# A change to a kernel

A Trainium2 kernel in raw Bass. Each change is traced through the code before it is run; then its result is given, and at the end why.

## The inputs

From the reference program:

~~~python
kernel_name = 'mk_dlrm_tower_d1_rec_r8_261d0f'
~~~

The reference program's inputs, by name, type and shape:

~~~text
dense_ctx: float32 [512, 16]
ids: int32 [512, 40]
tbl_0: float32 [125000, 16]
tbl_1: float32 [1250, 16]
tbl_2: float32 [125000, 16]
tbl_3: float32 [1250, 16]
tbl_4: float32 [125000, 16]
tbl_5: float32 [1250, 16]
tbl_6: float32 [1000, 16]
tbl_7: float32 [125000, 16]
tbl_8: float32 [1250, 16]
tbl_9: float32 [1000, 16]
tbl_10: float32 [1000, 16]
tbl_11: float32 [1000, 16]
tbl_12: float32 [12500, 16]
tbl_13: float32 [1250, 16]
tbl_14: float32 [1000, 16]
tbl_15: float32 [1000, 16]
tbl_16: float32 [1250, 16]
tbl_17: float32 [1000, 16]
tbl_18: float32 [125000, 16]
tbl_19: float32 [1250, 16]
tbl_20: float32 [1250, 16]
tbl_21: float32 [125000, 16]
tbl_22: float32 [125000, 16]
tbl_23: float32 [125000, 16]
tbl_24: float32 [1000, 16]
tbl_25: float32 [1250, 16]
tbl_26: float32 [12500, 16]
tbl_27: float32 [125000, 16]
tbl_28: float32 [1250, 16]
tbl_29: float32 [1250, 16]
tbl_30: float32 [12500, 16]
tbl_31: float32 [125000, 16]
tbl_32: float32 [1000, 16]
tbl_33: float32 [1250, 16]
tbl_34: float32 [1000, 16]
tbl_35: float32 [1000, 16]
tbl_36: float32 [125000, 16]
tbl_37: float32 [125000, 16]
tbl_38: float32 [1250, 16]
tbl_39: float32 [125000, 16]
W_top1: float32 [400, 512]
b_top1: float32 [512]
W_top2: float32 [512, 256]
b_top2: float32 [256]
W_top3: float32 [256, 1]
L0_rec_k0: float32 [128, 40, 40]
L0_rec_k1: float32 [128, 128, 40]
L0_rec_k2: float32 [128, 128, 40]
~~~

## The kernel

This version passes the check below.

~~~python
from contextlib import ExitStack
import concourse.bass as bass
from concourse import mybir
F32 = mybir.dt.float32
F32R = mybir.dt.float32r
BF16 = mybir.dt.bfloat16
I32 = mybir.dt.int32
ALU = mybir.AluOpType
ACT = mybir.ActivationFunctionType
AX = mybir.AxisListType
B = 512
M = 40
D = 16
H = 128
DENSE = 16
N1, N2 = 512, 256
P = 128
TILES = B // P
CH = 512
CHUNKS = D * P // CH
GB = P // D
NG = CH // P
TG = NG * CHUNKS
DT = 8
PARTS = 3
XK = PARTS * M
SHIFTS = M // 2 + 1
S_IN = P // M
KP = S_IN * M
K1B = SHIFTS // S_IN
P1_RING = 4
R = 4
BLOCKS = M // R
SLOTS = NG * BLOCKS
TSLOTS = CHUNKS * SLOTS
SHARE_GATHERING, SHARE_REST = "YZYZYZYZYZ", "ZYZYZZYZYZ"
GATHERING = 8
GATHER_AT = [m * 5 // 2 for m in range(M)]
BLK_BANKS = 4
TMP_RING = 4
ACC = 2
AT_U1, AT_PICK = 1, 8
AT_V = [3 + 4 * i for i in range(K1B)]
MM_LAG = 4
AT_X1 = 36
AT_G = 5
AT_FINAL = 3
AT_TURN = (36, 39)
AT_SPLIT = 26
AT_L3 = 26
L3_STEP = 5
AT_L3_END = AT_L3 + M // L3_STEP
FIRST = 32
WARM = 30
LAG = 2 * GB
BASE = 64
def share(k):
    return (SHARE_GATHERING if k % TSLOTS < GATHERING * BLOCKS else SHARE_REST)[k % BLOCKS]
def count(kind, k):
    if k < 0:
        return count(kind, k + TSLOTS) - count(kind, TSLOTS - 1)
    return sum(share(x) == kind for x in range(k + 1))
def adds(k):
    if k < 0:
        return adds(k + TSLOTS) - adds(TSLOTS - 1)
    return sum(share(x) == "Z" and not first_of(x) for x in range(k + 1))
def first_of(k):
    return share(k) not in [share(x) for x in range(k // BLOCKS * BLOCKS, k)]
NY, NZ, NADD = count("Y", TSLOTS - 1), count("Z", TSLOTS - 1), adds(TSLOTS - 1)
def misc_items(q, last):
    items = [(AT_G + BLOCKS * n, "G", n) for n in range(NG)]
    if not (last and q == CHUNKS - 1):
        items += [(AT_U1, "U1", 0), (AT_PICK, "PICK", 0)]
    if q == CHUNKS - 2 and not last:
        items += [(at, "T", i) for i, at in enumerate(AT_TURN)]
    return sorted(items)
MISC0 = 2
NMISC = sum(len(misc_items(q, False)) for q in range(CHUNKS))
assert NADD % TMP_RING == 0 and TSLOTS % BLK_BANKS == 0 and CHUNKS * K1B % P1_RING == 0
def misc_of(q, what, i, last):
    before = sum(len(misc_items(x, last)) for x in range(q))
    return before + [x[1:] for x in misc_items(q, last)].index((what, i))
def build(nc, t_):
    ctx = ExitStack()
    with ctx:
        def sb(name, shape, dt=F32):
            return ctx.enter_context(nc.sbuf_tensor(name, shape, dt))
        ids_now = sb("ids_now", [P, M], I32)
        emb = sb("emb", [P, M * D])
        rest = sb("rest", [P, D, M])
        parts = sb("parts", [P, D, XK], BF16)
        x0s = sb("x0s", [XK, CHUNKS * CH], BF16)
        x0t = sb("x0t", [P, 2, NG, M])
        u1 = sb("u1", [KP, CH])
        p1 = sb("p1", [KP, P1_RING, CH])
        x1h = sb("x1h", [H, 2, CH], F32R)
        x1l = sb("x1l", [H, 2, CH], F32R)
        acc = sb("acc", [P, 2, ACC + R, H])
        tmp_z = sb("tmp_z", [P, TMP_RING, R, H])
        x2t = sb("x2t", [P, 2, H])
        diag = sb("diag", [P, 2, GB, M + 1])
        mask = sb("mask", [P, GB])
        gsb = sb("gsb", [H, M + 1, P + LAG])
        k1h = sb("k1h", [H, M, H], F32R)
        k1l = sb("k1l", [H, M, H], F32R)
        k1raw = sb("k1raw", [H, M, H])
        k2w = sb("k2w", [H, M, H])
        k0w = sb("k0w", [KP, K1B, H])
        k0_turned = sb("k0_turned", [KP, K1B * H])
        rot = sb("rot", [XK, (K1B + 1) * KP], BF16)
        pick = sb("pick", [XK, M], BF16)
        ident_b = sb("ident_b", [P, P], BF16)
        ROT_N = (K1B + 1) * KP
        consts = sb("consts", [P, ROT_N + M + P])
        z1 = sb("z1", [P, B])
        z2 = sb("z2", [P, LAG + B])
        z3 = sb("z3", [P, LAG + B])
        dense = sb("dense", [DENSE, B])
        w1 = sb("w1", [P, 3, N1])
        w1d = sb("w1d", [DENSE, N1])
        w2 = sb("w2", [P, N1 // P, N2])
        w3 = sb("w3", [P, N2 // P])
        b1 = sb("b1", [P, N1 // P])
        b2 = sb("b2", [P, N2 // P])
        h1 = sb("h1", [P, N1 // P, B])
        h2 = sb("h2", [P, N2 // P, B])
        y = sb("y", [1, B])
        ps = ctx.enter_context(nc.psum_tensor("ps", [P, 8, CH], F32))
        ACC1, VB, MISC = 4, 5, 7
        L3_BANK = VB + 1
        H1_BANKS, H2_BANKS, Y_BANK = (ACC1, VB, VB + 1, 0), (1, 2), 3
        def sem(name):
            return ctx.enter_context(nc.semaphore(name))
        s_ids = sem("s_ids")
        s_const = sem("s_const")
        s_k0 = sem("s_k0")
        s_k1 = sem("s_k1")
        s_mask = sem("s_mask")
        s_tail = sem("s_tail")
        s_first = sem("s_first")
        s_gather = sem("s_gather")
        s_out = sem("s_out")
        s_sel = sem("s_sel")
        s_k1h = sem("s_k1h")
        s_k1l = sem("s_k1l")
        s_k0w = sem("s_k0w")
        s_zero = sem("s_zero")
        s_turned = sem("s_turned")
        s_x0s = sem("s_x0s")
        s_h1_ps, s_h1, s_h2_ps, s_h2, s_y_ps, s_y = (sem(x) for x in ("s_h1_ps", "s_h1", "s_h2_ps", "s_h2", "s_y_ps", "s_y"))
        s_part0 = sem("s_part0")
        s_rest = sem("s_rest")
        s_part1 = sem("s_part1")
        s_parts = sem("s_parts")
        s_misc = sem("s_misc")
        s_took = sem("s_took")
        s_v = sem("s_v")
        s_p1 = sem("s_p1")
        s_mm1 = sem("s_mm1")
        s_x1h = sem("s_x1h")
        s_x1l = sem("s_x1l")
        s_z1 = sem("s_z1")
        s_blk = sem("s_blk")
        s_y4 = sem("s_y4")
        s_z4 = sem("s_z4")
        s_add = sem("s_add")
        s_x2t = sem("s_x2t")
        s_diag = sem("s_diag")
        s_l3 = sem("s_l3")
        s_z3 = sem("s_z3")
        s_z2 = sem("s_z2")
        passed = sem("passed")
        def wait_alone(eng, s, value):
            eng.wait_ge(s, value)
            eng.sem_inc(passed, 1)
        def misc_count(t, q, what, i, last):
            return t * NMISC + (BASE + MISC0 + misc_of(q, what, i, last) + 1)
        def gathered(t):
            return t * (M * 16) + (M - FIRST) * 16
        def split_range(part):
            return (slice(0, FIRST), slice(FIRST, M), slice(0, M))[part]
        def tile_loop(eng, body):
            with eng.Fori(0, TILES - 1) as t:
                body(t, False)
            body(TILES - 1, True)
        block = ctx.enter_context(nc.Block())
        @block.sync
        def _(sp):
            def load(out, name, s):
                sp.dma_start(out, t_[name]).then_inc(s, 16)
            sp.dma_start(ids_now[:, :], t_["ids"][0:P, :]).then_inc(s_ids, 16)
            load(consts[:, :], "consts", s_const)
            load(k0w[:, :, :], "k0_straight", s_k0)
            load(k0_turned[:, :], "k0_turned", s_k0)
            load(mask[:, :], "mask", s_mask)
            load(k1raw[:, :, :], "k1", s_k1)
            load(k2w[:, :, :], "k2", s_tail)
            sp.dma_start(w1[:, :, :], t_["W_top1"][0:3 * P, :].rearrange("(k p) n -> p k n", p=P)
                         ).then_inc(s_tail, 16)
            sp.dma_start(w1d[:, :], t_["W_top1"][3 * P:3 * P + DENSE, :]).then_inc(s_tail, 16)
            sp.dma_start(w2[:, :, :], t_["W_top2"].rearrange("(k p) n -> p k n", p=P)).then_inc(s_tail, 16)
            load(w3[:, :], "w3", s_tail)
            load(b1[:, :], "b1", s_tail)
            load(b2[:, :], "b2", s_tail)
            load(dense[:, :], "dense", s_tail)
            sp.wait_ge(s_first, FIRST * 16)
            with sp.Fori(1, TILES) as t:
                sp.wait_ge(s_gather, t * (M * 16) - FIRST * 16)
                sp.dma_start(ids_now[:, :], t_["ids"][bass.ds(t * P, P), :]).then_inc(s_ids, 16)
            sp.wait_ge(s_y, 1)
            sp.dma_start(t_["out"], y[:, :]).then_inc(s_out, 16)
            sp.wait_ge(s_out, 16)
        @block.gpsimd
        def _(pool):
            pool.sem_inc(s_add, BASE)
            def gather(m, s):
                nc.gpsimd.indirect_dma_start(
                    emb[:, m * D:(m + 1) * D], None, t_[f"tbl_{m}"],
                    bass.IndirectOffsetOnAxis(ap=ids_now[:, m:m + 1], axis=0)).then_inc(s, 16)
            def tile(t, last):
                for k in range(TSLOTS):
                    if share(k) == "Z" and not first_of(k):
                        n = k // BLOCKS
                        wait_alone(pool, s_z4, t * NZ + (BASE + count("Z", k)))
                        wait_alone(pool, s_add, t * NADD + (BASE + adds(k) - 1))
                        nc.gpsimd.tensor_tensor(acc[:, n % 2, ACC:, :], acc[:, n % 2, ACC:, :],
                                                tmp_z[:, (adds(k) - 1) % TMP_RING, :, :],
                                                ALU.add).then_inc(s_add, 1)
                    if not last and k in GATHER_AT:
                        if k == 0:
                            wait_alone(pool, s_ids, (t + 2) * 16)
                            wait_alone(pool, s_rest, t + (BASE + 1))
                        gather(GATHER_AT.index(k), s_gather)
            pool.wait_ge(s_ids, 16)
            for m in range(M):
                gather(m, s_first if m < FIRST else s_gather)
            tile_loop(pool, tile)
        @block.scalar
        def _(act):
            for s in (s_took, s_x1h, s_z4, s_z2, s_z3):
                act.sem_inc(s, BASE)
            for s in (s_part0, s_part1):
                act.sem_inc(s, BASE - 1)
            act.wait_ge(s_const, 16)
            nc.scalar.copy(rot[:, :], consts[0:XK, 0:ROT_N])
            nc.scalar.copy(pick[:, :], consts[0:XK, ROT_N:ROT_N + M])
            nc.scalar.copy(ident_b[:, :], consts[:, ROT_N + M:ROT_N + M + P]).then_inc(s_sel, 1)
            act.wait_ge(s_k1, 16)
            for i in range(5):
                m = slice(i * M // 5, (i + 1) * M // 5)
                nc.scalar.copy(k1h[:, m, :], k1raw[:, m, :]).then_inc(s_k1h, 1)
            emb_dm = emb[:, :].rearrange("p (m d) -> p d m", m=M)
            x0_db = x0s[:, :].rearrange("p (b d) -> p d b", d=D)
            def split0(t, part=2):
                act.wait_ge(s_gather, gathered(t)) if part else act.wait_ge(s_first, FIRST * 16)
                m = split_range(part)
                nc.scalar.copy(parts[:, :, m], emb_dm[:, :, m]).then_inc(s_part0, 1)
            def split1(t, part=2):
                act.wait_ge(s_rest, t + (BASE + min(part, 1)))
                m = split_range(part)
                nc.scalar.copy(parts[:, :, M + m.start:M + m.stop], rest[:, :, m]).then_inc(s_part1, 1)
            def took_turned(i, bank, b, s):
                nc.scalar.copy(x0_db[:, i * DT:(i + 1) * DT, b],
                               ps[0:XK, bank, :].bitcast(BF16)[:, 0:DT * P].rearrange("p (d b) -> p d b", d=DT)[:, :, b]
                               ).then_inc(s, 1)
            def took_u1(c, value):
                wait_alone(act, s_p1, c * K1B + BASE)
                act.wait_ge(s_misc, value)
                nc.scalar.copy(u1[:, :], ps[0:KP, MISC, :]).then_inc(s_took, 1)
            def took_pick(slot, diag_value, value):
                wait_alone(act, s_diag, diag_value)
                act.wait_ge(s_misc, value)
                nc.scalar.copy(x0t[:, slot, :, :],
                               ps[:, MISC, 0:NG * M].rearrange("p (n m) -> p n m", m=M)).then_inc(s_took, 1)
            def contracted(place):
                nc.scalar.copy(gsb[:, :, place * GB:(place + 1) * GB].rearrange("p m b -> p b m"),
                               ps[:, MISC, 0:GB * (M + 1)].rearrange("p (b m) -> p b m", b=GB)).then_inc(s_took, 1)
            def lead_x1(c, slot):
                wait_alone(act, s_blk, (c - 1) * SLOTS + BASE)
                act.wait_ge(s_mm1, (c + 1) * K1B + BASE)
                nc.scalar.copy(x1h[:, slot, :], ps[:, ACC1, :]).then_inc(s_x1h, 1)
            def tile(t, last):
                for k in range(TSLOTS):
                    q, s = divmod(k, SLOTS)
                    c = t * CHUNKS + q
                    g, n, b = k // BLOCKS, s // BLOCKS, k % BLOCKS
                    if share(k) == "Z":
                        wait_alone(act, s_blk, t * TSLOTS + (BASE + k + 1))
                        if first_of(k):
                            wait_alone(act, s_x2t, t * TG + (BASE + g))
                            out = acc[:, g % 2, ACC:, :]
                        else:
                            wait_alone(act, s_add, t * NADD + (BASE + adds(k) - TMP_RING))
                            out = tmp_z[:, (adds(k) - 1) % TMP_RING, :, :]
                        for r in range(R):
                            m = R * b + r
                            last_ = nc.scalar.activation(out[:, r, :], ps[:, k % BLK_BANKS, r * H:(r + 1) * H],
                                                         ACT.Copy, scale=x0t[:, q % 2, n, m:m + 1])
                        last_.then_inc(s_z4, 1)
                    if q == CHUNKS - 2 and not last:
                        if s == AT_SPLIT:
                            split0(t + 1)
                        if s == AT_SPLIT + 4:
                            split1(t + 1)
                    if q == CHUNKS - 1 and s == AT_L3_END and not last:
                        act.wait_ge(s_l3, t + (BASE + 1))
                        nc.scalar.copy(z3[:, bass.ds(t * P, P)], ps[:, L3_BANK, 0:P]).then_inc(s_z3, 1)
                        nc.scalar.copy(z2[:, bass.ds(t * P, P)], gsb[:, M, 0:P]).then_inc(s_z2, 1)
                    if s == AT_X1 and not (last and q == CHUNKS - 1):
                        lead_x1(c + 1, (q + 1) % 2)
                    for at, what, i in misc_items(q, last):
                        if at != s:
                            continue
                        value = misc_count(t, q, what, i, last)
                        if what == "U1":
                            took_u1(c + 1, value)
                        if what == "PICK":
                            took_pick((q + 1) % 2, c * NG + BASE, value)
                        if what == "T":
                            act.wait_ge(s_misc, value)
                            took_turned(i, MISC, slice(0, P), s_took)
                        if what == "G":
                            wait_alone(act, s_z2, t + (BASE + (g == TG - 1 and not last)))
                            wait_alone(act, s_misc, value)
                            place = g + 1 if last else (g + 1) % TG
                            contracted(place)
            split0(0, 0)
            split1(0, 0)
            split0(0, 1)
            split1(0, 1)
            for i in range(D // DT):
                act.wait_ge(s_turned, i + 1)
                took_turned(i, i, slice(0, CH // D), s_x0s)
            took_u1(0, BASE + 1)
            took_pick(0, BASE, BASE + 2)
            for i in range(D // DT):
                took_turned(i, i, slice(CH // D, P), s_x0s)
            lead_x1(0, 0)
            tile_loop(act, tile)
            end = misc_count(TILES - 1, CHUNKS - 1, "G", NG - 1, True)
            act.wait_ge(s_misc, end + 1)
            contracted(TG + 1)
            act.wait_ge(s_took, end + 1)
            nc.scalar.copy(z2[:, (TILES - 1) * P:], gsb[:, M, :]).then_inc(s_z2, 1)
            act.wait_ge(s_misc, end + 2)
            nc.scalar.copy(z3[:, (TILES - 1) * P:], ps[:, MISC, 0:P + LAG]).then_inc(s_z3, 1)
            act.wait_ge(s_tail, 8 * 16)
            for i in range(N1 // P):
                act.wait_ge(s_h1_ps, i + 1)
                nc.scalar.activation(h1[:, i, :], ps[:, H1_BANKS[i], :], ACT.Relu, bias=b1[:, i:i + 1]).then_inc(s_h1, 1)
            for i in range(N2 // P):
                act.wait_ge(s_h2_ps, i + 1)
                nc.scalar.activation(h2[:, i, :], ps[:, H2_BANKS[i], :], ACT.Relu, bias=b2[:, i:i + 1]).then_inc(s_h2, 1)
            act.wait_ge(s_y_ps, 1)
            nc.scalar.copy(y[:, :], ps[0:1, Y_BANK, :]).then_inc(s_y, 1)
        @block.vector
        def _(dve):
            for s in (s_p1, s_x1l, s_z1, s_y4, s_x2t, s_diag):
                dve.sem_inc(s, BASE)
            for s in (s_rest, s_parts):
                dve.sem_inc(s, BASE - 1)
            for buf in (acc[:, 1, :, :], diag[:, 1, :, 0:M], gsb[:, :, 0:GB]):
                nc.vector.memset(buf, 0.0).then_inc(s_zero, 1)
            dve.wait_ge(s_mask, 16)
            for i in range(2):
                nc.vector.tensor_copy(diag[:, i, :, M], mask[:, :]).then_inc(s_zero, 1)
            dve.wait_ge(s_zero, 5)
            dve.wait_ge(s_k0, 32)
            k0_flat = k0w[:, :, :].rearrange("p k o -> p (k o)")
            nc.vector.tensor_tensor(k0_flat, k0_flat, k0_turned[:, :], ALU.add).then_inc(s_k0w, 1)
            for i in range(5):
                m = slice(i * M // 5, (i + 1) * M // 5)
                dve.wait_ge(s_k1h, i + 1)
                nc.vector.tensor_tensor(k1l[:, m, :], k1raw[:, m, :], k1h[:, m, :].bitcast(F32),
                                        ALU.subtract).then_inc(s_k1l, 1)
            emb_dm = emb[:, :].rearrange("p (m d) -> p d m", m=M)
            def split_rest(t, part=2):
                dve.wait_ge(s_part0, t + (BASE + min(part, 1)))
                m = split_range(part)
                nc.vector.tensor_tensor(rest[:, :, m], emb_dm[:, :, m], parts[:, :, m], ALU.subtract).then_inc(s_rest, 1)
            def split2(t, part=2):
                dve.wait_ge(s_part1, t + (BASE + min(part, 1)))
                m = split_range(part)
                nc.vector.tensor_tensor(parts[:, :, 2 * M + m.start:2 * M + m.stop], rest[:, :, m],
                                        parts[:, :, M + m.start:M + m.stop], ALU.subtract).then_inc(s_parts, 1)
            def pairs(c, q, i, u1_value):
                at = K1B * q + i
                wait_alone(dve, s_v, c * K1B + (BASE + i + 1))
                wait_alone(dve, s_mm1, c * K1B + (BASE + i + 1 - P1_RING))
                if i == 0:
                    wait_alone(dve, s_took, u1_value)
                nc.vector.tensor_tensor(p1[:, at % P1_RING, :], u1[:, :], ps[0:KP, VB + at % 2, :],
                                        ALU.mult).then_inc(s_p1, 1)
            def rest_x1(c, slot, cols):
                wait_alone(dve, s_x1h, c + (BASE + 1))
                nc.vector.tensor_tensor(x1l[:, slot, :], ps[:, ACC1, :], x1h[:, slot, :].bitcast(F32),
                                        ALU.subtract).then_inc(s_x1l, 1)
                nc.vector.tensor_reduce(z1[:, cols], ps[:, ACC1, :].rearrange("p (b d) -> p b d", d=D),
                                        AX.X, ALU.add).then_inc(s_z1, 1)
            def final(t, g, contracted):
                slot = (g - 1) % 2
                k = g * BLOCKS - 1
                wait_alone(dve, s_y4, t * (R * NY) + (BASE + R * count("Y", k)))
                wait_alone(dve, s_add, t * NADD + (BASE + adds(k)))
                wait_alone(dve, s_misc, contracted)
                nc.vector.tensor_reduce(x2t[:, slot, :], acc[:, slot, :, :].rearrange("p r h -> p h r"),
                                        AX.X, ALU.add).then_inc(s_x2t, 1)
            def tile(t, last):
                for k in range(TSLOTS):
                    q, s = divmod(k, SLOTS)
                    c = t * CHUNKS + q
                    g, n, b = k // BLOCKS, s // BLOCKS, k % BLOCKS
                    def contracted(x):
                        if x >= 0:
                            return misc_count(t, (x + 1) // NG, "G", (x + 1) % NG, last)
                        return misc_count(t - 1, (x + 1 + TG) // NG, "G", (x + 1 + TG) % NG, False)
                    if share(k) == "Y":
                        wait_alone(dve, s_blk, t * TSLOTS + (BASE + k + 1))
                        done = BASE + R * (count("Y", k) - 1)
                        if first_of(k):
                            wait_alone(dve, s_x2t, t * TG + (BASE + g))
                        for r in range(R):
                            m = R * b + r
                            out = acc[:, g % 2, r % ACC, :]
                            src = ps[:, k % BLK_BANKS, r * H:(r + 1) * H]
                            factor = x0t[:, q % 2, n, m:m + 1]
                            if first_of(k) and r < ACC:
                                nc.vector.tensor_scalar(out, src, factor, None, ALU.mult).then_inc(s_y4, 1)
                            else:
                                wait_alone(dve, s_y4, t * (R * NY) + (done + r - ACC + 1))
                                nc.vector.scalar_tensor_tensor(out=out, in0=src, scalar=factor, in1=out,
                                                               op0=ALU.mult, op1=ALU.add).then_inc(s_y4, 1)
                    if b == AT_FINAL:
                        final(t, g, contracted(g - 3))
                    if b == AT_G:
                        wait_alone(dve, s_misc, contracted(g - 2))
                        wait_alone(dve, s_blk, t * TSLOTS + (BASE + q * SLOTS + 1))
                        nc.vector.tensor_tensor(diag[:, g % 2, :, 0:M],
                                                x0t[:, q % 2, n, :].unsqueeze(1).to_broadcast([P, GB, M]),
                                                mask[:, :].unsqueeze(2).to_broadcast([P, GB, M]),
                                                ALU.mult).then_inc(s_diag, 1)
                    if not (last and q == CHUNKS - 1):
                        for i in range(K1B):
                            if s == AT_V[i] + 1:
                                pairs(c + 1, (q + 1) % CHUNKS, i, misc_count(t, q, "U1", 0, last))
                        if s == AT_X1 + 1:
                            rest_x1(c + 1, (q + 1) % 2, bass.ds((c + 1) * (CH // D), CH // D) if not last
                                    else slice((c + 1) * (CH // D), (c + 2) * (CH // D)))
                    if q == CHUNKS - 2 and not last:
                        if s == AT_SPLIT + 2:
                            split_rest(t + 1)
                        if s == AT_SPLIT + 6:
                            split2(t + 1)
            for part in range(2):
                split_rest(0, part)
                split2(0, part)
            for i in range(K1B):
                pairs(0, 0, i, BASE + 1)
            rest_x1(0, 0, slice(0, CH // D))
            tile_loop(dve, tile)
            final(TILES - 1, TG, misc_count(TILES - 1, (TG - 2) // NG, "G", (TG - 2) % NG, True))
        @block.tensor
        def _(pe):
            for s in (s_misc, s_v, s_mm1, s_blk, s_l3):
                pe.sem_inc(s, BASE)
            def bank_free(value):
                pe.wait_ge(s_took, value - 1)
            def turn(i, bank, s):
                out = ps[0:XK, bank, :].bitcast(BF16)
                for d in range(DT):
                    last = nc.tensor.transpose(out[:, d * P:(d + 1) * P], parts[:, i * DT + d, :], ident_b[:, :])
                last.then_inc(s, 1)
            def three_copies(q, value):
                bank_free(value)
                nc.tensor.matmul(ps[0:KP, MISC, :], rot[:, K1B * KP:(K1B + 1) * KP], x0s[:, q * CH:(q + 1) * CH],
                                 start=True, stop=True).then_inc(s_misc, 1)
            def turn_back(q, value):
                bank_free(value)
                for n in range(NG):
                    col = q * CH + n * P
                    last = nc.tensor.matmul(ps[:, MISC, n * M:(n + 1) * M], x0s[:, col:col + P], pick[:, :],
                                            start=True, stop=True)
                last.then_inc(s_misc, 1)
            def rotated(c, q, i):
                pe.wait_ge(s_p1, c * K1B + (BASE + i - 1))
                nc.tensor.matmul(ps[0:KP, VB + (K1B * q + i) % 2, :], rot[:, i * KP:(i + 1) * KP],
                                 x0s[:, q * CH:(q + 1) * CH], start=True, stop=True).then_inc(s_v, 1)
            def layer1(c, q, i):
                if i == 0:
                    pe.wait_ge(s_z1, c + BASE)
                pe.wait_ge(s_p1, c * K1B + (BASE + i + 1))
                nc.tensor.matmul(ps[:, ACC1, :], k0w[:, i, :], p1[:, (K1B * q + i) % P1_RING, :],
                                 start=(i == 0), stop=(i == K1B - 1)).then_inc(s_mm1, 1)
            def contract(g, x2t_value, diag_value, value):
                pe.wait_ge(s_x2t, x2t_value)
                pe.wait_ge(s_diag, diag_value)
                bank_free(value)
                nc.tensor.matmul(ps[:, MISC, 0:GB * (M + 1)], x2t[:, (g - 1) % 2, :],
                                 diag[:, (g - 1) % 2, :, :].rearrange("p b m -> p (b m)"),
                                 start=True, stop=True).then_inc(s_misc, 1)
            def layer3(bank, n, fields):
                for m in fields:
                    mm = nc.tensor.matmul(ps[:, bank, 0:n], k2w[:, m, :], gsb[:, m, 0:n],
                                          start=(m == 0), stop=(m == M - 1))
                return mm
            def tile(t, last):
                for k in range(TSLOTS):
                    q, s = divmod(k, SLOTS)
                    c = t * CHUNKS + q
                    g, n, b = k // BLOCKS, s // BLOCKS, k % BLOCKS
                    if s == 0:
                        pe.wait_ge(s_x1l, c + (BASE + 1))
                    old = k - BLK_BANKS
                    if share(old) == "Y":
                        pe.wait_ge(s_y4, t * (R * NY) + (BASE + R * count("Y", old)))
                    else:
                        pe.wait_ge(s_z4, t * NZ + (BASE + count("Z", old)))
                    cols = slice(n * P, (n + 1) * P)
                    for i, (x_, w_) in enumerate(((x1h, k1h), (x1h, k1l), (x1l, k1h))):
                        mm = nc.tensor.matmul(ps[:, k % BLK_BANKS, :], x_[:, q % 2, cols],
                                              w_[:, R * b:R * (b + 1), :].rearrange("p m o -> p (m o)"),
                                              start=(i == 0), stop=(i == 2))
                    mm.then_inc(s_blk, 1)
                    if not (last and q == CHUNKS - 1):
                        nq = (q + 1) % CHUNKS
                        for i in range(K1B):
                            if s == AT_V[i]:
                                if q == 0 and i == 0:
                                    pe.wait_ge(s_z3, t + BASE)
                                rotated(c + 1, nq, i)
                            if s == AT_V[i] + MM_LAG:
                                layer1(c + 1, nq, i)
                    if q == CHUNKS - 1 and AT_L3 <= s < AT_L3_END and not last:
                        if s == AT_L3:
                            pe.wait_ge(s_p1, (c + 1) * K1B + (BASE + K1B - 1))
                            pe.wait_ge(s_took, misc_count(t, q, "G", (AT_L3 - 1) // BLOCKS, last))
                        mm = layer3(L3_BANK, P, range((s - AT_L3) * L3_STEP, (s - AT_L3 + 1) * L3_STEP))
                        if s == AT_L3_END - 1:
                            mm.then_inc(s_l3, 1)
                    for at, what, i in misc_items(q, last):
                        if at != s:
                            continue
                        value = misc_count(t, q, what, i, last)
                        if what == "U1":
                            three_copies((q + 1) % CHUNKS, value)
                        if what == "PICK":
                            turn_back((q + 1) % CHUNKS, value)
                        if what == "T":
                            pe.wait_ge(s_parts, t + (BASE + 2))
                            bank_free(value)
                            turn(i, MISC, s_misc)
                        if what == "G":
                            contract(g, t * TG + (BASE + g + 1), t * TG + (BASE + g), value)
            pe.wait_ge(s_sel, 1)
            pe.wait_ge(s_part0, BASE)
            for i in range(WARM):
                nc.tensor.matmul(ps[0:KP, L3_BANK, :], rot[:, 0:KP], rot[:, 0:CH], start=True, stop=True)
            pe.wait_ge(s_parts, BASE + 1)
            for i in range(D // DT):
                turn(i, i, s_turned)
            pe.wait_ge(s_x0s, D // DT)
            three_copies(0, BASE + 1)
            rotated(0, 0, 0)
            turn_back(0, BASE + 2)
            rotated(0, 0, 1)
            pe.wait_ge(s_k0w, 1)
            for i in range(K1B):
                layer1(0, 0, i)
                if i + 2 < K1B:
                    rotated(0, 0, i + 2)
            pe.wait_ge(s_x0s, 2 * (D // DT))
            pe.wait_ge(s_k1l, 5)
            pe.wait_ge(s_zero, 5)
            pe.wait_ge(s_tail, 8 * 16)
            pe.wait_ge(s_took, BASE + MISC0)
            tile_loop(pe, tile)
            end = misc_count(TILES - 1, CHUNKS - 1, "G", NG - 1, True)
            pe.wait_ge(s_z1, BASE + TILES * CHUNKS)
            pe.wait_ge(s_z3, BASE + TILES - 1)
            def top1(i, k, start=False, stop=False):
                w, z = ((w1[:, 0, :], z1[:, :]), (w1[:, 1, :], z2[:, LAG:]), (w1[:, 2, :], z3[:, LAG:]),
                        (w1d[:, :], dense[:, :]))[k]
                return nc.tensor.matmul(ps[:, H1_BANKS[i], :], w[:, i * P:(i + 1) * P], z, start=start, stop=stop)
            for i in range(2):
                top1(i, 0, start=True)
                top1(i, 3)
            contract(TG, BASE + TILES * TG + 1, BASE + TILES * TG, end + 1)
            top1(2, 0, start=True)
            top1(2, 3)
            pe.wait_ge(s_took, end + 1)
            layer3(MISC, P + LAG, range(M)).then_inc(s_misc, 1)
            pe.wait_ge(s_y4, BASE + TILES * R * NY)
            pe.wait_ge(s_z4, BASE + TILES * NZ)
            top1(3, 0, start=True)
            top1(3, 3)
            pe.wait_ge(s_z2, BASE + TILES)
            for i in range(N1 // P):
                top1(i, 1)
            pe.wait_ge(s_z3, BASE + TILES)
            for i in range(N1 // P):
                top1(i, 2, stop=True).then_inc(s_h1_ps, 1)
            for i in range(N2 // P):
                for k in range(N1 // P):
                    pe.wait_ge(s_h1, k + 1)
                    mm = nc.tensor.matmul(ps[:, H2_BANKS[i], :], w2[:, k, i * P:(i + 1) * P], h1[:, k, :],
                                          start=(k == 0), stop=(k == N1 // P - 1))
                mm.then_inc(s_h2_ps, 1)
            for k in range(N2 // P):
                pe.wait_ge(s_h2, k + 1)
                mm = nc.tensor.matmul(ps[0:1, Y_BANK, :], w3[:, k:k + 1], h2[:, k, :],
                                      start=(k == 0), stop=(k == N2 // P - 1))
            mm.then_inc(s_y_ps, 1)
def lay_out(inputs):
    import numpy as np
    a = {f"tbl_{m}": inputs[f"tbl_{m}"] for m in range(M)}
    a["ids"] = inputs["ids"]
    a["dense"] = inputs["dense_ctx"].T
    k0 = inputs["L0_rec_k0"].transpose(1, 2, 0)
    straight = np.zeros((KP, K1B, H), k0.dtype)
    turned = np.zeros((KP, K1B, H), k0.dtype)
    fields = np.arange(M)
    for s in range(SHIFTS):
        k, i = divmod(s, S_IN)
        other = (fields + s) % M
        straight[i * M:(i + 1) * M, k] = k0[fields, other]
        if 0 < s < M // 2:
            turned[i * M:(i + 1) * M, k] = k0[other, fields]
    a["k0_straight"] = straight
    a["k0_turned"] = turned.reshape(KP, K1B * H)
    a["k1"] = inputs["L0_rec_k1"].transpose(1, 2, 0)
    a["k2"] = inputs["L0_rec_k2"].transpose(1, 2, 0)
    a["W_top1"] = inputs["W_top1"]
    a["W_top2"] = inputs["W_top2"]
    a["w3"] = inputs["W_top3"].reshape(N2 // P, P).T
    a["b1"] = inputs["b_top1"].reshape(N1 // P, P).T
    a["b2"] = inputs["b_top2"].reshape(N2 // P, P).T
    m_of = np.arange(XK) % M
    rows = np.arange(KP)
    shift = [(rows % M + k * S_IN + rows // M) % M for k in range(K1B)] + [rows % M]
    consts = np.zeros((P, (K1B + 1) * KP + M + P), np.float32)
    consts[0:XK, 0:(K1B + 1) * KP] = m_of[:, None] == np.concatenate(shift)[None, :]
    consts[0:XK, (K1B + 1) * KP:(K1B + 1) * KP + M] = m_of[:, None] == fields[None, :]
    consts[:, (K1B + 1) * KP + M:] = np.eye(P)
    a["consts"] = consts
    a["mask"] = (np.arange(P)[:, None] // D == np.arange(GB)[None, :]).astype(np.float32)
    return {k: np.ascontiguousarray(v) for k, v in a.items()}
def kernel(**inputs):
    import numpy as np
    import concourse.bacc as bacc
    from concourse.bass_utils import run_bass_kernel_spmd
    nc = bacc.Bacc("TRN2", target_bir_lowering=False, num_devices=1)
    laid = lay_out({k: np.asarray(v) for k, v in inputs.items()})
    tensors = {k: nc.dram_tensor(f"in_{k}", v.shape, mybir.dt.from_np(v.dtype), kind="ExternalInput").ap()
               for k, v in laid.items()}
    out = nc.dram_tensor("out_y", (B, 1), F32, kind="ExternalOutput").ap()
    tensors["out"] = out.rearrange("b o -> o b")
    build(nc, tensors)
    r = run_bass_kernel_spmd(nc, [{f"in_{k}": v for k, v in laid.items()}], core_ids=[0])
    return r.results[0]["out_y"]
~~~

## The check

Each version is built for the chip and then run in the instruction-level simulator with its race detector on. The run must end, and the outputs must be finite and agree with the reference within bounds. A version can fail by a data race, a semaphore race, a deadlock, NaN or inf, wrong values, a read of memory that it has not written, or a refusal by the build. The simulator fills memory that was never written with NaN and refuses most reads of bytes that still belong to an earlier tile. The race detector takes semaphore waits and drains, with what follows from them, as order. Queue order serves between TensorE's matmuls and transposes, except in the row-tile case below; on another engine it does not order a compute instruction's write after an earlier compute instruction's read, whatever the distance. It also counts as data races, when nothing orders them, two engines on one PSUM bank and 32-partition quadrant, reads included; two matmuls from different row tiles of one tiling mode into one bank and quadrant; and two Pool instructions in which different Q7 cores both read or both write the same 16 partitions, the cores being counted from each operand's start partition. A wait on an engine's compute instruction covers its earlier compute instructions. Most reads of SBUF or PSUM bytes last written under another tensor's name are refused, padding included.

## Change 1, to the kernel above

~~~diff
--- before.py
+++ after.py
@@ -39,15 +39,15 @@
 BLK_BANKS = 4
 TMP_RING = 4
 ACC = 2
-AT_U1, AT_PICK = 1, 8
-AT_V = [3 + 4 * i for i in range(K1B)]
-MM_LAG = 4
-AT_X1 = 36
-AT_G = 5
-AT_FINAL = 3
-AT_TURN = (36, 39)
-AT_SPLIT = 26
-AT_L3 = 26
+AT_U1, AT_PICK = 1, 11
+AT_V = [2 + 4 * i for i in range(K1B)]
+MM_LAG = 6
+AT_X1 = 35
+AT_G = 7
+AT_FINAL, AT_DIAG = 3, 5
+AT_TURN = (33, 35)
+AT_SPLIT = 22
+AT_L3 = 28
 L3_STEP = 5
 AT_L3_END = AT_L3 + M // L3_STEP
 FIRST = 32
@@ -432,7 +432,7 @@
                                                                op0=ALU.mult, op1=ALU.add).then_inc(s_y4, 1)
                     if b == AT_FINAL:
                         final(t, g, contracted(g - 3))
-                    if b == AT_G:
+                    if b == AT_DIAG:
                         wait_alone(dve, s_misc, contracted(g - 2))
                         wait_alone(dve, s_blk, t * TSLOTS + (BASE + q * SLOTS + 1))
                         nc.vector.tensor_tensor(diag[:, g % 2, :, 0:M],
~~~

### Trace

1. The diff, hunk by hunk.
- Hunk 1, constants. PICK moves 8→11 (bank 7, `x0t`). `AT_V` becomes 2,6,…,26 (banks 5/6, `s_v`). `MM_LAG` 6 puts `layer1` at 8,12,…,32 (bank 4, `s_mm1`). `AT_X1` is 35 (`x1h`, `x1l`, `z1`). `AT_G` is 7, so G is at 7,17,27,37 (bank 7, `gsb`). `AT_TURN` is 33,35 (bank 7, `x0s`). `AT_SPLIT` is 22 (`parts`, `rest`). `AT_L3` is 28, so `AT_L3_END` is 36 (bank 6).
- Hunk 2. The `diag` write is keyed on `AT_DIAG` = 5, its old slot.
- No shape, buffer or engine assignment changes.

2. Bank 7 order. For q=0,1,3 the list is U1(1), G0(7), PICK(11), G1(17), G2(27), G3(37). For q=2 it is U1, G0, PICK, G1, G2, T0(33), T1(35), G3(37), where T used to follow G3. No two share a slot. `NMISC` = 6+6+8+6 = 26. `misc_of` derives each value from the same sorted list, and TensorE and ScalarE both walk that list. Each matmul group first runs `bank_free(value)`, a wait for `s_took >= value-1`, so the previous contents have been copied out. The renumbering is consistent on both sides.

3. Do the negative indices in `contracted(x)` still resolve? x=-1 gives q=4, whose list starts U1, G0 like q=0; the value is (t-1)*26+BASE+2+26+2, which is tile t's G0. x=-2 at t=0 gives -26+BASE+2+26 = BASE+2, which the prologue reached through `three_copies` and `turn_back`. Both are satisfiable and name the intended item.

4. `diag` at b=5, G at b=7. Group g writes `diag[g % 2]`, last read by contract(g-1) at slot 10(g-1)+7. The write waits `contracted(g - 2)`, which is G item g-1, so the read is over. contract(g) reads `(g-1) % 2` and waits `s_diag` for BASE+16t+g, the write one group earlier. `final` at b=3 writes `x2t[(g-1)%2]`, last read by contract(g-2), and waits `contracted(g - 3)`, item g-2. Moving G from 5 to 7 leaves it before slot 10g+13 and 10g+15, so no circular wait appears.

5. `x0t` and PICK at 11. Could ScalarE overwrite slot (q+1)%2 while chunk c-1 is still read? `s_diag >= c*NG+BASE` covers the four diag reads. The factor reads at slots 36..39 of the previous chunk need more: TensorE, before slot 11, has waited for `s_y4` and `s_z4` of slots up to 7, and then increments `s_misc`, on which `took_pick` waits. Both engines' reads are covered. For the new data, G1 at 17 runs `bank_free`, so later `s_blk` values carry the copy to VectorE and back to ScalarE itself. Chunk c+1's first reads come 29 slots later.

6. V banks and `p1`. `rotated(i)` at 2+4i waits for i-1 pairs, which is pair i-2, the last reader of that bank; its VectorE slot is 4i-5. `pairs(i)` at 3+4i waits for layer1(i-4), at TensorE slot 4i-8. `layer1(i)` at 8+4i waits for pair i. With i=0: rotated 2, pairs 3, layer1 8. With i=3: 14, 15, 20; the ring wait is for no layer1 of this chunk. With i=6: 26, 27, 32, needing layer1(2) at 16. Four ring slots suffice and no engine waits on a later one.

7. `u1`. `three_copies` is at slot 1, `took_u1` waits all earlier pairs, and pairs(0) at 3 waits `s_took` for `u1_value`. The gap shrank from pairs at 4, but the wait holds it.

8. Bank 4. layer1(6) ends at slot 32; `lead_x1` at 35 waits `s_mm1` for (c+1)*7+BASE of the target chunk. `rest_x1` at 36 waits `s_x1h`. The next layer1(0) waits `s_z1`. The `x1h` slot is freed by `s_blk >= (c-1)*SLOTS+BASE`, and `x1l` inherits this through `s_x1h`. TensorE waits `s_x1l` at s=0.

9. Bank 6 shared with `layer3`, q=3. Target chunk nq=0 uses bank 6 for odd i; the last is i=5 at slot 22, read by pairs at 23. Slot 28 waits `s_p1 >= (c+1)*7+BASE+6`, six pairs, so that read is done. i=6 at 26 lies in bank 5. Steps run 28..35 with fields 0..39, `s_l3` increments at 35, and ScalarE copies at 36 after waiting. The next bank 6 write is rotated(0) for nq=1 at q=0, s=2: parity 7%2=1, bank 6. There `pe.wait_ge(s_z3, t + BASE)` stands before it. This is guarded.

10. `gsb` at `layer3`. Columns 0:128 need places 0..15. Place 15 comes from g=14, slot 27. The index `(AT_L3 - 1) // BLOCKS` = 27//10 = 2 names G2, so TensorE waits that copy at 28; with `AT_G` 7 the item does precede it. ScalarE at slot 27 needs only `s_blk` of slot 27, already issued, so no deadlock. Place 0 is rewritten by G3 at 37, after the `s_l3` wait and the z2 copy at 36, and it waits `s_z2 >= t+BASE+1`. The order 35, 36, 37 closes this overwrite.

11. Split for the next tile. Gathers end at k=97 (q=2, s=17). split0 at s=22 is closer than before but waits `s_gather >= gathered(t+1)`, the full count of 640(t+1)+128. The Trainium skill's page on DMA says completion is only known at the full count; this total includes every gather issued on `s_gather` so far, so nothing can stand in for a missing one. Then split_rest 24 waits `s_part0`, split1 26 waits `s_rest`, split2 28 waits `s_part1`, and turn at 33 waits `s_parts >= t+BASE+2`. Initial BASE-1 plus two parts gives BASE+1; tile t adds one, so t+BASE+2 is correct.

12. Could split0 overwrite `parts` still being transposed? The previous turn was acknowledged to ScalarE through `s_misc` a tile earlier, or, in the first tile, through `s_turned` in the prologue. `rest` is rewritten after `s_part0`, which follows that same chain through `s_parts`, including VectorE's own old read.

13. `x0s` overwrite at 33/35. Remaining readers at q=2 are three_copies 1, turn_back 11, rotated up to 26, all earlier on TensorE than the transpose whose `s_misc` ScalarE waits for; that wait covers the earlier ones. New readers at q=3 start with U1, whose `bank_free` requires G3's copy, later than T1. At slot 35 ScalarE does `lead_x1` (needing slot 32) and then T1; TensorE's T1 needs only T0. No cycle.

14. Tail. The last tile omits T at q=2, and U1, PICK, L3 and X1 at q=3; G3 at 37 uses place 16, and `contracted(TG + 1)` reaches column 144 = P+LAG. End values are computed, and `final(TILES-1, TG, …)` waits G item 14. Bank reuse for H1 is guarded by `s_z1`, `s_z3`, `s_y4`, `s_z4` as printed.

15. Weighing. Every moved access is still behind a counted wait, and all slot orders that the waits assume (26 before 28, 27 before 28, 35/36/37, 26 before 33) hold. The riskiest access is `layer3` on bank 6 and `gsb` at slot 28, closed by `pe.wait_ge(s_took, misc_count(t, q, "G", (AT_L3 - 1) // BLOCKS, last))` and the `s_p1` wait. The forecast is a pass.

Verdict before the run: it passes the check (chance of passing: 93 in 100).

### Result

The version passed the check.

## Why change 1 passed

A near version deadlocked:

~~~text
DeadlockException: Deadlock detected!
simulate(): machine quiescent with 25 timeline(s) still parked — deadlock:
  Core 0: PE waits for ACT, ACT waits for PE.
  The program has branches, so an instruction said to be still to come may never run.
  Core 0: PE is stuck at I-8668 (Matmult, kernel.py:503): s_took (Sem127) is 90 and must be >= 91. ACT I-1443 (TensorCopy, kernel.py:269) adds 1 on each pass of its loop, and ACT is stuck in that loop at I-2631; 48 more instructions would add to it.
[cut]
~~~

From that version to this one:

~~~diff
--- before.py
+++ after.py
@@ -48,5 +48,5 @@
 AT_TURN = (33, 35)
 AT_SPLIT = 22
-AT_L3 = 27
+AT_L3 = 28
 L3_STEP = 5
 AT_L3_END = AT_L3 + M // L3_STEP
~~~

The tightest place is `layer3` in the last chunk of a tile. In TensorE's `tile`, the block guarded by `AT_L3 <= s < AT_L3_END` stands before the loop over `misc_items`. At `s == AT_L3` it waits for `s_took` to reach the count of G item `(AT_L3 - 1) // BLOCKS`. With `AT_G = 7`, G2 is issued at slot 27. With `AT_L3 = 28` the index is 2 and `contract` for G2 was issued one slot earlier, so ScalarE can copy it out and the wait is met.

With `AT_L3 = 27` the index is still 26 // 10 = 2, but the wait comes ahead of G2's own `contract` in the same pass. For the first tile the value is 64 + 2 + 24 + 1 = 91, G2 being item 24. ScalarE has taken everything through G1, which gives 90. The message prints exactly this: `s_took (Sem127) is 90 and must be >= 91`, with PE and ACT waiting on each other. ScalarE waits for a matmul that stands behind TensorE's wait.

The kernel before the change had G2 at 25 and `AT_L3 = 26`, the same margin of one slot. The deciding rule comes from the code: a wait cannot be met by work issued later on its own queue. The message confirms it.

On a chip. No chip run of this version is shown, and a pass in the simulator leaves that open.

The trace in hindsight. The forecast was right. Step 10 decided it: it computed 27//10 = 2, named G2, and noted that "with `AT_G` 7 the item does precede it". Step 15 picked that same `s_took` wait as the line closing the riskiest access. The near version's 90 against 91 shows that the margin is a single slot. Step 10 did not spell out that the `layer3` block precedes the `misc_items` loop within a slot, which is why slot 27 itself is too early. One sentence of step 10 is too narrow: ScalarE at slot 27 does not need "only `s_blk`". It also waits for `s_add` before its block, and for `s_z2` and G2's `s_misc` before the copy; that `s_misc` wait is what closes the circle in the near version. The step's conclusion stands, because G2's `contract` is issued at slot 27, before the wait at 28. The pass supports steps 2, 6, 9 and 13, whose recounted slots and semaphore values hold, and none of the steps rested on left-out lines.

To carry over. When slot constants of a hand-scheduled kernel move, check for each wait that any work of the waiting engine on which it depends, directly or through other engines, is issued earlier on that engine's own queue, including the order of the blocks inside one slot.
